# A change to a kernel

A Trainium2 kernel in Tile. Each change is traced through the code before it is run; then its result is given, and at the end why.

## The inputs

The reference program's inputs, by name, type and shape:

~~~text
x: float32 [6250, 128]
src: int32 [100000]
dst: int32 [100000]
edge_type_32: int32 [100000]
node_type_16: int32 [6250]
L0_gnn_Wk: float32 [2, 16, 128, 128]
L0_gnn_Wq: float32 [2, 16, 128, 128]
L0_gnn_Wv: float32 [2, 16, 128, 128]
L0_gnn_Wa: float32 [2, 16, 128, 128]
L0_gnn_Watt: float32 [2, 8, 32, 16, 16]
L0_gnn_Wmsg: float32 [2, 8, 32, 16, 16]
L0_gnn_pri: float32 [2, 8, 32]
L0_gnn_skip: float32 [2, 16]
L0_gnn_ln_g: float32 [2, 128]
L0_gnn_ln_b: float32 [2, 128]
L0_gnn_ff_w: float32 [128, 128]
L0_gnn_ff_b: float32 [128]
~~~

## The kernel

This version passes the check below. Parts that the changes do not touch are left out, as marked.

~~~python
from contextlib import ExitStack
import concourse.bass as bass
import concourse.tile as tile
from concourse import mybir
from concourse.bass import ds
from concourse.masks import make_identity
from concourse._compat import with_exitstack
F32 = mybir.dt.float32
BF16 = mybir.dt.bfloat16
I32 = mybir.dt.int32
U32 = mybir.dt.uint32
AF = mybir.ActivationFunctionType
ALU = mybir.AluOpType
AX = mybir.AxisListType
PSUM = bass.MemoryType.PSUM
DRAM = bass.MemoryType.DRAM
P = 128
J = 17
BIG = 1.0e30
LN_EPS = 1e-5
SB = 4
NC = 4
# ... lines 23 to 28 stand in the diff
MIXED_SLOTS = (42, 20, 16, 14, 9)
OWN, REST = 26, 2
AHEAD = 4
def windows_of_types(n, pad, types, width):
# ... lines 33 to 35 left out
    for t in range(1, types):
# ... lines 37 to 39 left out
        low.append(max(0, int((mean - 5.0 * dev) // P) * P))
        high.append(int(mean + 5.0 * dev) + 1)
    assert n / types + pad + 5.0 * math.sqrt(n / types) <= width
# ... lines 43 to 45 left out
def kernel_body(
    ctx: ExitStack,
    tc: tile.TileContext,
    x: bass.AP,
    src: bass.AP,
    dst: bass.AP,
    etype: bass.AP,
    ntype: bass.AP,
    Wk: bass.AP,
    Wq: bass.AP,
    Wv: bass.AP,
    Wa: bass.AP,
    Watt: bass.AP,
    Wmsg: bass.AP,
    pri: bass.AP,
    skip: bass.AP,
    ln_g: bass.AP,
    ln_b: bass.AP,
    ff_w: bass.AP,
    ff_b: bass.AP,
    out: bass.AP,
):
    nc = tc.nc
    N, D = out.shape
    NP = x.shape[0]
    NT = NP // P
    EC = src.shape[1]
    NCH = EC // J
    L, TY, _, _ = Wk.shape
    _, H, RT, HS, _ = Watt.shape
    HP = H // 2
    TG = RT // 16
    TC = TY // NC
    LOW = bins_of_degrees(P * EC / N)
    CB, MB = len(OWN_SLOTS), len(MIXED_SLOTS)
    KB = list(OWN_SLOTS) * NC + list(MIXED_SLOTS)
    NB = len(KB)
# ... lines 83 to 88 stand in the diff
    NO = [sum(KB[:b]) for b in range(NB)]
    RK = (KB[TOP] - OWN) // REST
    assert KB[TOP] == OWN + RK * REST and RK * REST * H <= P and REST == 2
    PAD = P * EC + P
    STB0 = 4
    NEAR = 64
    assert D == P and H * HS == D and H == 8 and HS == 16 and EC % J == 0 and NP > N and L == 2
    assert max(KB) * H + P <= 512 and max(KB) <= P and min(KB) >= CH and NR >= NP and NB <= P and TY == NC * TC
    WIN = SB * P
    LO, HI, NS = windows_of_types(N, NP - N, TY, WIN)
    assert NS <= NT
    WC = max(HI[t] - LO[t] for t in range(TY)) + WIN
    WB = -(-WC // P)
    assert AHEAD <= SB and AHEAD <= TY and WC >= SB * P
    keep = ctx.enter_context(tc.tile_pool(name="keep", bufs=1))
    wts = ctx.enter_context(tc.tile_pool(name="wts", bufs=1))
    dram = ctx.enter_context(tc.tile_pool(name="dram", bufs=1, space=DRAM))
    tabs = [dram.tile([(NR if l else NP) * RT, 2 * D], F32, name=f"tab{l}") for l in range(L)]
    kvs = dram.tile([PAD, 1], I32, name="kvs")
    typed = dram.tile([NB, P], BF16, name="typed")
    hqx = dram.tile([NR, 3 * D], F32, name="hqx")
    hqd, xrd = hqx[:, :2 * D], hqx[:, 2 * D:]
    qrd = dram.tile([NR, D], F32, name="qrd")
    ident = keep.tile([P, P], F32, name="ident")
    make_identity(nc, ident)
    ell = keep.tile([P, KS], I32, name="ell")
    neg = keep.tile([P, sum(KB)], BF16, name="neg")
    rows_of = keep.tile([P, P], F32, name="rows_of")
    node_of = keep.tile([P, P], F32, name="node_of")
    nth = keep.tile([P, RK], F32, name="nth")
    degr = keep.tile([P, NB], F32, name="degr")
# ... lines 120 to 126 stand in the diff
    deepest = keep.tile([1, 1], I32, name="deepest")
    tyr = keep.tile([NB, P], BF16, name="tyr")
    all_rows = keep.tile([NB, P], BF16, name="all_rows")
    nc.vector.memset(all_rows, 1.0)
    wkqv = wts.tile([P, 3, TY, D], F32, name="wkqv")
    wqa = wts.tile([P, 2, TY, D], F32, name="wqa")
    wq0, wa = wqa[:, 0], wqa[:, 1]
    bd = wts.tile([P, 2, RT, 2 * HS], F32, name="bd")
# ... lines 135 to 145 stand in the diff
    assert 2 * RT <= P and H * HS * HS == 2 * RT * 2 * HS
    def load_by_type(l, queue):
        puts = [queue.dma_start(
            by_type[i * RT:(i + 1) * RT].rearrange("t (h c) -> t h c", h=H),
            w[l].rearrange("h t d e -> t h (d e)")) for i, w in enumerate((Watt, Wmsg))]
        return puts + [queue.dma_start(prit, pri[l].unsqueeze(1).to_broadcast([H, HS, RT]))]
    def turned(ps):
        for i in range(2):
            for e in range(HS):
                nc.tensor.transpose(
                    ps[i][:, e * RT:(e + 1) * RT],
                    by_type[i * RT:(i + 1) * RT].rearrange("t (c e) -> t c e", e=HS)[:, :, e],
                    ident[i * RT:(i + 1) * RT, i * RT:(i + 1) * RT])
        return [p[:, :HS * RT].rearrange("p (e t) -> p t e", e=HS) for p in ps]
    def spread_edge_weights(by_e):
        nc.vector.tensor_scalar(prit, prit, 1.0 / float(HS) ** 0.5, None, op0=ALU.mult)
        for a in range(2):
            nc.vector.scalar_tensor_tensor(
                bdk[:, :, a * HS:(a + 1) * HS], by_e[0], pair_of[:, a:a + 1],
                prit.unsqueeze(2).to_broadcast([P, RT, HS]), op0=ALU.mult, op1=ALU.mult)
# ... lines 166 to 169 left out
    def load_first():
        for t0, t1 in ((0, AHEAD), (AHEAD, TY)):
            for i, w in enumerate((Wk, Wv)):
                nc.scalar.dma_start(wkqv[:, i, t0:t1], w[0, t0:t1].rearrange("t d o -> d t o"))
    def load_next(queue):
# ... lines 175 to 183 stand in the diff
    def superblocks(n):
        k = -(-n // SB)
        for c in range(k):
            yield n * c // k, n * (c + 1) // k - n * c // k
    def superblocks_of_slots(many):
# ... lines 189 to 196 left out
        def sums(cut):
            at = [sum(cut[:j]) for j in range(len(cut))]
            return [(i0, k) for i0, k in zip(at, cut)]
        return min((sums(cut) for cut in cuts(len(many), -(-len(many) // SB))),
                   key=lambda of: max(sum(many[i0:i0 + k]) for i0, k in of))
# ... lines 202 to 229 left out
    on = On()
# ... lines 231 to 239 left out
        for _ in linear_steps(pool, types, ntb, hT, n, outs):
# ... lines 241 to 243 left out
        some = 2 if len(types) > TC else TC
# ... lines 245 to 253 left out
    def linear_of(pool, nps, types, ntb, hT, n, w):
        types = list(types)
        some, ps = 2 if len(types) > TC else TC, None
        for t0 in range(0, len(types), some):
            xms = list(masked(pool, types[t0:t0 + some], ntb, hT, n))
# ... lines 259 to 270 left out
            on.tensor.transpose(tr[:, i * P:(i + 1) * P], src_of(i), ident)
        return tr
    def table_block(pool, ps_pool, kT, vT, i, share, bufs, store, take=None, spare=None):
# ... lines 274 to 280 stand in the diff
                    pt = spare(made // 3) if spare and made % 3 == 0 else None
                    if pt is None:
                        pt = ps_pool.tile([P, SB * P], F32, name="tb")
# ... lines 284 to 287 left out
                    c0 = half * D + hp * 2 * HS
                    to = st[:, :, c0:c0 + 2 * HS]
# ... lines 290 to 294 left out
            store(tg, st)
# ... lines 296 to 335 left out
    tp = prep.enter_context(tc.tile_pool(name="tp", bufs=2))
# ... lines 337 to 354 left out
    half = wide // 2
# ... lines 356 to 359 left out
    above = pp.tile([P, P], F32, name="above")
    nc.vector.tensor_scalar(above, colf, rowf, None, op0=ALU.is_gt)
# ... lines 362 to 379 left out
    nc.vector.tensor_reduce(firstmost, toward, axis=AX.X, op=ALU.max)
# ... lines 381 to 383 left out
    nc.vector.tensor_scalar(ahead, ahead_f, float(NP - 1), None, op0=ALU.min)
    xa = tp.tile([P, SB, D], F32, name="xg", bufs=2)
    for e in range(AHEAD):
        nc.gpsimd.indirect_dma_start(
            out=xa[:, e, :], out_offset=None, in_=x,
            in_offset=bass.IndirectOffsetOnAxis(ap=ahead[:, e:e + 1], axis=0))
# ... lines 390 to 392 left out
    sums_t = tp.tile([P, 4, SB * P * 2], F32, name="sums_t", tag="st", bufs=STB0)[:, :, :wide]
    cnt_t, run_t, at_t, got_t = (sums_t[:, i] for i in range(4))
    ahead_rows = pp.tile([P, TG, AHEAD], I32, name="ahead_rows")
    for tg in range(TG):
        nc.vector.tensor_scalar(ahead_rows[:, tg], ahead_f, float(TG), float(tg),
# ... lines 398 to 404 left out
    c_pss = [tnb.tile([P, SB * P], F32, name="tb") for _ in range(2)]
    b_pss = [tnb.tile([P, SB * P], F32, name="tb") for _ in range(2)]
    for m, pss in ((ones_b, c_pss), (upto_b, b_pss)):
        for h, ps in enumerate(pss):
            nc.tensor.matmul(ps[:, :half], m, ty1f[:, h * half:(h + 1) * half],
                             start=True, stop=True)
# ... lines 411 to 417 stand in the diff
    def put0(st, rows_of_piece):
        put = nc.gpsimd.indirect_dma_start(
            out=tabs[0].rearrange("(n t) c -> n (t c)", t=16),
            out_offset=bass.IndirectOffsetOnAxis(ap=rows_of_piece, axis=0),
            in_=st.rearrange("p t c -> p (t c)"), in_offset=None,
            bounds_check=NP * TG - 1, oob_is_err=False)
        for other in tables0:
            tc.declare_no_dep(put.ins, other.ins, reason="rows of other nodes")
        tables0.append(put)
# ... lines 427 to 440 left out
    def ahead_steps():
# ... lines 442 to 445 left out
        for _ in rest:
            yield
            break
        for e in range(AHEAD):
            def store(tg, st, e=e):
                put0(st, ahead_rows[:, tg, e:e + 1])
# ... lines 452 to 456 left out
        for _ in range(n):
            next(ahead_work, None)
    for i in range(2):
        takes.append(tp.tile([P, 16, 2 * D], F32, name="st", bufs=STB0))
# ... lines 461 to 494 left out
    for c0, i0 in enumerate(cuts[:3]):
# ... lines 496 to 547 left out
    nc.vector.scalar_tensor_tensor(kvi, srci, float(RT), eti, op0=ALU.mult, op1=ALU.add)
# ... lines 549 to 553 left out
    for tg in range(TG):
# ... lines 555 to 597 left out
        nc.tensor.matmul(pre_ps, above, deg, start=True, stop=True)
# ... lines 599 to 632 left out
    def degrees(got):
# ... lines 634 to 644 left out
        at = sums[:, 3 * NEAR:5 * NEAR].rearrange("p (a c) -> p a c", a=2)
# ... lines 646 to 655 left out
        whole = pp.tile([P, NEAR], I32, name="whole")
# ... lines 657 to 700 left out
    with tc.If(unsorted > 0):
        found = []
        for _ in degrees_any(found):
# ... lines 704 to 708 left out
        with tc.For_i(0, EC, 1) as j:
# ... lines 710 to 720 left out
            same = pp.tile([P, P], F32, name="same")
# ... lines 722 to 736 left out
            spare = pp.tile([P, 1], F32, name="spare")
# ... lines 738 to 757 left out
    with tc.manual_schedule(engines={mybir.EngineType.Pool, *engines}):
        def rank_order():
# ... lines 760 to 795 left out
            many, upto, placed, limits = (sums[:, i] for i in range(4))
# ... lines 797 to 894 left out
            for n, (i0, k) in enumerate(superblocks(NT)):
# ... lines 896 to 911 left out
                told.append((i0, k, ol, ov))
# ... lines 913 to 915 left out
            meta = pp.tile([P, 4, NB], F32, name="meta")
            nc.vector.tensor_copy(meta, say_ps)
            nc.vector.tensor_copy(start, meta[:, 1])
            nc.vector.tensor_copy(degr, meta[:, 2])
            nc.vector.tensor_scalar(nonempty, degr, 0.0, None, op0=ALU.is_gt)
            gap = pp.tile([P, NB], F32, name="gap")
            nc.vector.tensor_scalar(gap, meta[:, 0], 0.0, None, op0=ALU.is_equal)
# ... lines 923 to 929 left out
            nc.vector.tensor_tensor_scan(upto, ones[:, :NB], gaps[:, 1], float(N + 1),
                                         op0=ALU.mult, op1=ALU.add)
            nc.vector.tensor_tensor(upto, upto, gaps[:, 1], op=ALU.subtract)
            nc.vector.tensor_tensor(upto, upto, gaps[:, 0], op=ALU.add)
            nc.vector.tensor_tensor(gap, gap, upto, op=ALU.mult)
# ... lines 935 to 941 stand in the diff
                                    op0=ALU.add, op1=ALU.min)
            ty_ps = pps.tile([NB, P], F32, name="ps")
            nc.tensor.transpose(ty_ps, meta[:, 3], ident)
# ... lines 945 to 949 left out
            beside = limits_of(meta, full, rest_at)
            stored = []
            for i0, k in superblocks(NB):
                for b in range(i0, i0 + k):
                    nc.gpsimd.indirect_dma_start(
                        out=ell[:, KO[b]:KO[b] + (OWN if b == TOP else KB[b])], out_offset=None,
                        in_=kvs[:],
                        in_offset=bass.IndirectOffsetOnAxis(ap=start[:, b:b + 1], axis=0))
# ... lines 958 to 962 left out
                if stored:
                    nc.sync.dma_start(*stored.pop())
                xr = tp.tile([P, SB, D], F32, name="xr")
                for i in range(k):
                    nc.gpsimd.indirect_dma_start(
                        out=xr[:, i, :], out_offset=None, in_=x,
# ... lines 969 to 981 left out
        def limits_of(meta, full, rest_at):
# ... lines 983 to 985 left out
            many = pp.tile([P, 1], I32, name="many_rows")
# ... lines 987 to 1015 left out
            at = pp.tile([P, 1], I32, name="rest_at")
# ... lines 1017 to 1059 left out
        held = {}
# ... lines 1061 to 1087 left out
        def linears0(got, t):
            b0, b1, _ = spans(t)
# ... lines 1090 to 1092 left out
            at = nc.values_load(shift_t[0:1, t:t + 1], engines=engines, min_val=0,
# ... lines 1094 to 1133 left out
        for n, _ in enumerate(ahead_work):
# ... lines 1135 to 1137 left out
        for _ in first:
            pass
        nc.sync.dma_start(wq0, Wq[0].rearrange("t d o -> d t o"))
        nc.sync.dma_start(wa, Wa[0].rearrange("t d o -> d t o"))
        for t in range(TY):
            b0, _, b1 = spans(t)
            beside = linears0(got, t + 1) if t + 1 < TY else iter(())
            if t + 2 < TY:
                fetch(t + 2)
            for b in range(b0, b1):
                def store(tg, st, b=b):
                    put0(st, rows1[:, tg, b:b + 1])
                share = (1, 3) if stage in ("gathers", "done") else ()
                for half, _ in enumerate(table_block(tp, tnb, *got[t], b - b0, share, STB0, store)):
                    next(beside, None)
                    stage = next(ranking, "done")
            for _ in beside:
                pass
        for _ in ranking:
            pass
    prep.close()
    def arm(fast):
        puts = []
# ... lines 1161 to 1168 stand in the diff
        nc.vector.memset(eps, LN_EPS)
        nps = ctx2.enter_context(tc.tile_pool(name="nps", bufs=2 if fast else 5, space=PSUM))
        turn = [0]
        if fast:
            assert max(OWN, *KB[:TOP], *KB[TOP + 1:]) * H <= 2 * D
        tps = ctx2.enter_context(tc.tile_pool(name="tps", bufs=4 if fast else 3, space=PSUM))
        hold, standing = ctx2.enter_context(ExitStack()), {}
        def stand(**tiles):
            hold.close()
            standing.clear()
            if tiles:
                pool = hold.enter_context(tc.tile_pool(name="hold", bufs=1, space=PSUM))
                standing.update((name, pool.tile(shape, F32, name=name))
                                for name, shape in tiles.items())
        sbs = []
        if fast:
            mixed = [(NC * CB + i0, k, range(TY)) for i0, k in superblocks(MB)]
            evenly = sorted(superblocks_of_slots(OWN_SLOTS),
                            key=lambda at: sum(OWN_SLOTS[at[0]:at[0] + at[1]]))
            for c in range(NC):
# ... lines 1189 to 1192 left out
                    cut += [(i0, 2) for i0 in range(SB - 2, 1, -2)] + [(1, 1), (0, 1)]
                sbs += [(c * CB + i0, k, range(c * TC, (c + 1) * TC)) for i0, k in cut]
                sbs += mixed[c:c + 1]
            assert len(mixed) < NC
# ... lines 1197 to 1203 stand in the diff
                .to_broadcast([P, k * P]))
            return ntb
        def types_made(i0, k):
            by = npl.tile([NB, SB, P], BF16, name="by")
            on.vector.tensor_tensor(by[:, :k], tyr.unsqueeze(1).to_broadcast([NB, k, P]),
                                    ident[:NB, i0:i0 + k].unsqueeze(2).to_broadcast([NB, k, P]),
                                    op=ALU.mult)
            yield
            ps = nps.tile([P, SB * P], F32, name="nb")
# ... lines 1213 to 1219 stand in the diff
            hr = npl.tile([P, SB, D], F32, name="hr", bufs=3 if fast else 1)
            nc.sync.dma_start(hr[:, :k], rows(of, i0, k))
            return hr
        def q_rows(ps, k, q):
            qT = npl.tile([P, SB * P], F32, name="qT", tag="th")
# ... lines 1225 to 1229 left out
        def queries0(got, i0, k, types):
            hr = old_rows(xrd, i0, k)
            if fast:
                ntb = yield from types_made(i0, k)
                yield
            else:
                ntb = types_of(i0, k)
            hT = transposed(nps, lambda i: hr[:, i, :], k)
            yield
            ps = yield from linear_of(npl, nps, types, ntb, hT, k * P, wq0)
            yield
            q = ep.tile([P, SB, D], F32, name="q")
# ... lines 1242 to 1248 stand in the diff
            yield
        def edges(l):
            stand(acc=[P, SB * P], wq=[P, SB * P])
            queries = queries1 if l else queries0
            got, work, pieces, idle, closing = [], [], [], [0.0], []
            for _ in queries(got, *sbs[0]):
                pass
            def spread(work, gen, steps, slots):
                work.append([gen, steps / slots, 0.0])
            def tick(n):
                if late and not pieces:
# ... lines 1260 to 1263 left out
                for of in (work, pieces):
                    if of and not (of is pieces and closing):
                        w = of[0]
                        w[2] += w[1] * n
                        while w[2] >= 1.0:
                            w[2] -= 1.0
                            if next(w[0], of) is of:
                                of.pop(0)
                                break
            def rush(of, gen):
                while any(w[0] is gen for w in of):
                    for _ in of.pop(0)[0]:
# ... lines 1276 to 1283 left out
            def query(s, i):
                at = (2 + turn[0] % 2) * D
# ... lines 1286 to 1293 left out
            def finished(s, i, chunks, kvt, a, sums, den, part=None):
                i0, k, _ = sbs[s]
# ... lines 1296 to 1301 left out
                if i0 + i == TOP:
                    rest, chunks = kvt[-1], chunks[:-1]
# ... lines 1304 to 1331 left out
                on.vector.tensor_reduce(to, w[:, j0:j1].rearrange("p k h -> p h k"),
                                        axis=AX.X, op=ALU.add)
# ... lines 1334 to 1382 left out
                on.vector.tensor_reduce(sums[:, i, :], acc.rearrange("p k c -> p c k"),
                                        axis=AX.X, op=ALU.add)
# ... lines 1385 to 1387 left out
                if i == k - 1 and (part is None or carried):
                    spread(work, nodes(l, *sbs[s], sums, den, *got[s][1:], lambda gen: table(s, gen)),
                           (42 if l else 33) + (0 if len(sbs[s][2]) == TC else 13 if l else 41),
                           room(s))
            def asking(s):
                if l == 0 and mixed(s + 1):
                    return 26
                return 0.5 * GB[sbs[s][0]]
            def room(s):
                then = min(s + 1, len(sbs) - 1)
                if l or mixed(s):
                    return slots(then) - 0.5 * GB[sbs[then][0]]
                if s + 2 >= len(sbs):
                    return 0.5 * (slots(then) - 0.5 * GB[sbs[then][0]])
                return slots(then) - max(18, asking(then)) + 8
            def mixed(s):
                return l == 0 and s < len(sbs) and len(sbs[s][2]) > TC
            tables = {}
            def pace(s):
                return max(PIECE, 0.9 * slots(s + 2) / (TG * sbs[s][1]))
            def table(s, gen):
                if gen is None:
                    if s - 2 in tables:
                        rush(pieces, tables[s - 2])
# ... lines 1412 to 1418 stand in the diff
                if s + 1 < len(sbs):
                    asked = queries(got, *sbs[s + 1])
                    spread(work, asked, 24 if mixed(s + 1) else 11 if l == 0 else 8, asking(s))
                sums = ep.tile([P, SB, D], F32, name="sums")
                den = ep.tile([P, SB, H], F32, name="den")
                for i in range(k):
                    b = i0 + i
                    K = KB[b]
                    a = ep.tile([P, max(KB), H], F32, name="a")
                    own = OWN if b == TOP else K
                    chunks = [(j, min(j + CH, own)) for j in range(0, own, CH)]
                    if b == TOP:
                        chunks.append((OWN, OWN + REST))
# ... lines 1432 to 1438 stand in the diff
                            if i + 1 < k:
                                then.append(query(s, i + 1))
                            elif asked and (end or work == [] or all(w[0] is not asked
                                                                     for w in work)):
                                rush(work, asked)
                                then.append(query(s + 1, 0))
                    cut = 0
                    if b == sbs[-1][0] + sbs[-1][1] - 1:
                        cut = (K - 2 * CH) // CH
                        assert cut > 0 and (K + 1) * H <= 2 * D and K < max(KB)
                    for j0, j1 in chunks:
# ... lines 1450 to 1456 stand in the diff
                            get = nc.gpsimd.indirect_dma_start(
                                out=kv[:, j - j0, :], out_offset=None, in_=tabs[l][:],
                                in_offset=bass.IndirectOffsetOnAxis(ap=ell[:, at:at + 1], axis=0))
                            gathered[0] = True
# ... lines 1461 to 1464 left out
                            elif at == KO[sbs[0][0]]:
                                for load in load_next(nc.sync):
                                    after(load, get, "the first table goes first")
                        kk = kv[:, :c, :D]
                        rest = b == TOP and j0 == OWN
                        if rest:
                            moved(rows_of, got[s][0][:, i, :], kv[:, 2, :D])
                        of = kv[:, 2, :D] if rest else q
# ... lines 1473 to 1476 left out
                        to = (kv[:, 3, D:D + c * H].rearrange("p (k h) -> p k h", h=H) if rest
                              else a[:, j0:j1, :])
                        nc.vector.tensor_reduce(to, kk.rearrange("p k (h d) -> p k h d", h=H),
                                                axis=AX.X, op=ALU.add)
                        if rest:
                            nc.vector.tensor_tensor(
                                kv[:, 3, :RK * c * H].rearrange("p (r c) -> p r c", r=RK),
                                nth.unsqueeze(2).to_broadcast([P, RK, c * H]),
                                kv[:, 3, D:D + c * H].unsqueeze(1).to_broadcast([P, RK, c * H]),
                                op=ALU.mult)
                        if cut and len(kvt) == cut:
                            for _ in before:
                                pass
                            before = finished(s, i, chunks[:cut], kvt[:cut], a, sums, den,
# ... lines 1491 to 1496 left out
                    for _ in before:
                        pass
                    if not then:
                        step(end=True)
# ... lines 1501 to 1506 stand in the diff
            for n, _ in enumerate(before):
                if n >= 4:
                    more(pieces)
            stand(spare0=[P, SB * P], spare1=[P, SB * P])
            while results:
                put_out(*results.pop(0)[1])
            while work or pieces or late:
                if late and not pieces:
                    later()
                more(work)
                for _ in range(1 if work else 3):
                    more(pieces)
            stand()
            while results:
                put_out(*results.pop(0)[1])
        def normalized(acc, den, i0, k):
            rd = ep.tile([P, SB, H], F32, name="rd")
            on.vector.reciprocal(rd[:, :k], den[:, :k])
            yield
            on.vector.tensor_tensor(
# ... lines 1527 to 1533 stand in the diff
                rd[:, :k].rearrange("p i h -> p (i h)").unsqueeze(2).to_broadcast([P, k * H, HS]),
                op=ALU.mult)
            return hag
# ... lines 1537 to 1544 left out
        def rstd_of(mv, k, ends=True):
            rs = npl.tile([P, SB], F32, name="rs")
            using_functions(on.scalar.activation(rs[:, :k], mv[:, :k, 1], AF.Ln, bias=eps))
            v = npl.tile([P, SB], F32, name="v")
            on.vector.tensor_scalar(v[:, :k], mv[:, :k, 1], LN_EPS, -0.5, op0=ALU.add, op1=ALU.mult)
            yield
            root = on.scalar.activation(rs[:, :k], rs[:, :k], AF.Exp, scale=-0.5)
# ... lines 1552 to 1554 left out
            t = npl.tile([P, SB], F32, name="t")
            on.vector.tensor_tensor(t[:, :k], rs[:, :k], rs[:, :k], op=ALU.mult)
# ... lines 1557 to 1559 left out
            on.vector.scalar_tensor_tensor(rs[:, :k], t[:, :k], 1.5, rs[:, :k],
                                           op0=ALU.add, op1=ALU.mult)
            yield
            return rs
        def stats(mv, what, k):
            bn = npl.tile([P, SB, 6], F32, name="bn")
# ... lines 1566 to 1568 left out
            for i in range(k):
                on.vector.bn_aggr(mv[:, i, :], bn[:, i])
            yield
        def rest_of_f(k, xr):
            f = nps.tile([P, SB * P], F32, name="nb")
            to = f[:, :k * P].rearrange("p (i d) -> p i d", i=k)
            on.tensor.matmul(to, one_row, ffb.unsqueeze(1).to_broadcast([1, k, D]),
                             start=True, stop=False)
            on.tensor.matmul(to, ident, xr[:, :k], start=False, stop=False)
            return f
        def nodes(l, i0, k, types, sums, den, ntb, hr, table):
# ... lines 1580 to 1586 stand in the diff
            yield
            y = yield from linear_of(npl, nps, types, ntb, hT, n, wa)
            yield
            th = npl.tile([P, SB * P], F32, name="th")
            functions_from("natural_log_exp_and_others", using_functions(
                on.scalar.activation(th[:, :n], y[:, :n], AF.Tanh, scale=0.5)))
            hb = npl.tile([P, SB, D], F32, name="hb")
            for i in range(k):
                on.scalar.activation(hb[:, i, :], hr[:, i, :], AF.Copy,
# ... lines 1596 to 1602 left out
            hq = npl.tile([P, SB, 2, D], F32, name="hs")
            hs = hq[:, :, 0]
            mv = npl.tile([P, SB, 2], F32, name="mv")
            for i in range(k):
                on.vector.scalar_tensor_tensor(
                    hs[:, i, :], t2[:, i * P:(i + 1) * P], alpha[:, l, i0 + i:i0 + i + 1],
                    hb[:, i, :], op0=ALU.mult, op1=ALU.add)
            yield
# ... lines 1611 to 1621 stand in the diff
                xr = old_rows(xrd, i0, k)
            f = rest_of_f(k, xr) if last and final else None
            hT = transposed(nps, lambda i: hs[:, i, :], k)
            yield
            if not last:
                if fast and i0 == sbs[0][0]:
                    spread_edge_weights(turned(
                        [tps.tile([P, SB * P], F32, name="tb") for _ in range(2)]))
                if fast and len(types) > TC:
                    h2 = npl.tile([P, SB * P], F32, name="h2", tag="hb")
# ... lines 1632 to 1635 left out
                    for js in ((0, 1), (2,)):
                        outs += [nps.tile([P, SB * P], F32, name="nb") for _ in js]
                        for t0 in range(0, TY, 2):
                            xms = list(masked(npl, types[t0:t0 + 2], ntb, h2, n))
                            yield
                            for t, xm in xms:
                                for j in js:
                                    on.tensor.matmul(outs[j][:, :n], wkqv[:, j, t, :], xm[:, :n],
                                                     start=(t == 0), stop=(t == TY - 1))
                            yield
                        for j in js[:2 - js[0]]:
                            to = npl.tile([P, SB * P], F32, name=f"kvT{j}", bufs=2)
# ... lines 1648 to 1678 left out
                if not final:
                    table(pieces_of(i0, k, outs[0], outs[1]))
                return
            h2 = npl.tile([P, SB * P], F32, name="h2", tag="th")
# ... lines 1683 to 1686 left out
            for i in range(k):
                s = slice(i * P, (i + 1) * P)
                on.tensor.matmul(f[:, s], h2[:, s], ffw, start=False, stop=(i == k - 1))
            yield
            yield from stats(mv, lambda i: f[:, i * P:(i + 1) * P], k)
            rs = yield from rstd_of(mv, k)
            o = npl.tile([P, SB * P], F32, name="o", tag="kvT0", bufs=2).rearrange(
                "p (i d) -> p i d", i=SB)
            for i in range(k):
                on.vector.tensor_scalar(o[:, i, :], f[:, i * P:(i + 1) * P], mv[:, i, 0:1],
                                        rs[:, i:i + 1], op0=ALU.subtract, op1=ALU.mult)
                if fast and not final:
                    results.append([7 + 2 * i, (o, i0, i)])
                else:
                    put_out(o, i0, i)
        late, gathered = [], [False]
        def later():
            for what in late:
# ... lines 1705 to 1716 stand in the diff
                for other in puts:
                    tc.declare_no_dep(put.ins, other.ins, reason="rows of other nodes")
                puts.append(put)
        def spare(n):
            return standing.get(f"spare{n % 2}")
        def pieces_of(i0, k, kT, vT, final=False):
            def steps(gen):
                for _ in gen:
                    for _ in range(2):
# ... lines 1726 to 1735 stand in the diff
            b = i0 + i
            put = nc.gpsimd.indirect_dma_start(
                out=out, out_offset=bass.IndirectOffsetOnAxis(ap=node[:, b:b + 1], axis=0),
                in_=o[:, i, :], in_offset=None, bounds_check=N - 1, oob_is_err=False)
            if fast:
                for other in outs_put:
                    tc.declare_no_dep(put.ins, other.ins, reason="rows of other nodes")
                outs_put.append(put)
        def edges_any(l):
            with tc.tile_pool(name="sp", bufs=1) as sp:
                if l == 0:
                    for i0, k, types in sbs:
                        got = []
                        for _ in queries0(got, i0, k, types):
# ... lines 1750 to 1764 left out
                with tc.For_i(0, rounds, 1):
                    for b in range(NB):
# ... lines 1767 to 1770 left out
                        kv = sp.tile([P, 2 * D], F32, name="skv", bufs=2)
# ... lines 1772 to 1780 left out
                        nc.vector.tensor_reduce(a, kv[:, :D].rearrange("p (h d) -> p h d", h=H),
                                                axis=AX.X, op=ALU.add)
# ... lines 1783 to 1810 left out
        if not fast:
            for i0, k in superblocks(NT):
                n = k * P
                hr = old_rows(x, i0, k)
                nti4 = npl.tile([P, SB * P], I32, name="nti4")
# ... lines 1816 to 1818 left out
                outs = [nps.tile([P, SB * P], F32, name="nb") for _ in range(2)]
                typed_linear(npl, range(TY), nti4, hT, n, [(outs[j], wkqv[:, j]) for j in range(2)])
                for j in range(2):
                    to = npl.tile([P, SB * P], F32, name=f"kvT{j}", bufs=2)
                    nc.scalar.copy(to[:, :n], outs[j][:, :n])
                    outs[j] = to
                for i in range(k):
                    def store(tg, st, b=i0 + i):
                        nc.sync.dma_start(
                            tabs[0].rearrange("(n g t) c -> g n (t c)", g=TG, t=16)[
                                tg, b * P:(b + 1) * P, :],
                            st.rearrange("p t c -> p (t c)"))
                    for _ in table_block(ep, tps, outs[0], outs[1], i, (), STB, store):
                        pass
        for l in range(L):
            if l == 0:
                if not fast:
                    load_next(nc.scalar)
# ... lines 1837 to 1843 stand in the diff
                edges_any(l)
    full = nc.values_load(over[0:1, 0:1], min_val=0, max_val=1)
    with tc.If(full < 1) as cmp:
# ... lines 1847 to 1852 left out
_WEIGHTS = ['Wk', 'Wq', 'Wv', 'Wa', 'Watt', 'Wmsg', 'pri', 'skip', 'ln_g', 'ln_b', 'ff_w', 'ff_b']
def _padded(a, shape, fill):
    import numpy as _np
    a = _np.asarray(a)
    out = _np.full(shape, fill, a.dtype)
    out.reshape(-1)[:a.size] = a.reshape(-1)
    return out
def kernel(**inputs):
# ... lines 1861 to 1863 left out
    n, d = inputs["x"].shape
    e = inputs["src"].shape[0]
# ... lines 1866 to 1878 left out
    for name, a in given.items():
        arrays[f"in_{name}_dram"] = a
        args.append(nc.dram_tensor(f"in_{name}_dram", a.shape, mybir.dt.from_np(a.dtype),
                                   kind="ExternalInput").ap())
    args.append(nc.dram_tensor("out_0_dram", (n, d), F32, kind="ExternalOutput").ap())
# ... lines 1884 to 1887 left out
~~~

## The check

Each version is built for the chip and then run in the instruction-level simulator with its race detector on. The run must end, and the outputs must be finite and agree with the reference within bounds. A version can fail by a data race, a semaphore race, a deadlock, NaN or inf, wrong values, a read of memory that it has not written, or a refusal by the build. The simulator fills memory that was never written with NaN and refuses most reads of bytes that still belong to an earlier tile. Tile gives a tile its slot at its first write; tiles of one tag take their slots in the order in which the code first writes them, while other ready work may be reordered; a deadlock over slots is found when the kernel is built.

## Change 1, to the kernel above

~~~diff
--- before.py
+++ after.py
@@ -23,6 +23,7 @@
 BINS = P // NC
 CH = 4
 PIECE = 6
+RING = 10
 def bins_of_degrees(lam):
     return max(0, int(lam - 3.0 * lam ** 0.5))
 OWN_SLOTS = (25, 21, 19, 18, 17, 16, 15, 15, 14, 12, 11)
@@ -83,6 +84,7 @@
     MIXED0 = NC * CB * P
     NR = NB * P
     TOP = NC * CB
+    LAST = TOP - CB
     GB = [OWN + REST if b == TOP else KB[b] for b in range(NB)]
     KO = [sum(GB[:b]) for b in range(NB)]
     KS = sum(GB)
@@ -120,7 +122,7 @@
     nonempty = keep.tile([P, NB], F32, name="nonempty")
     start = keep.tile([P, NB], I32, name="start")
     node = keep.tile([P, NB], I32, name="node")
-    row2 = keep.tile([P, TG, NB], I32, name="row2")
+    row2 = keep.tile([P, TG], I32, name="row2")
     alpha = keep.tile([P, L, NB], F32, name="alpha")
     beta = keep.tile([P, L, NB], F32, name="beta")
     over = keep.tile([1, 1], I32, name="over")
@@ -135,11 +137,10 @@
     bdk, bdv = bd[:, 0], bd[:, 1]
     pair_of = wts.tile([P, 2], F32, name="pair_of")
     prit = wts.tile([P, RT], F32, name="prit")
-    gt = wts.tile([P, L, D], F32, name="gt")
-    bt = wts.tile([P, L, D], F32, name="bt")
-    ffw = wts.tile([P, D], F32, name="ffw")
-    ffb = wts.tile([1, D], F32, name="ffb")
-    one_row = wts.tile([1, P], F32, name="one_row")
+    gbt = wts.tile([P, 2, D], F32, name="gbt")
+    assert TY >= 5 and L == 2
+    gt, bt = (gbt[:, 0], wq0[:, 0]), (gbt[:, 1], wq0[:, 1])
+    ffw, ffb, one_row = wq0[:, 2], wq0[0:1, 3], wq0[0:1, 4]
     def load_typed(to, w, queue=nc.scalar):
         return queue.dma_start(to, w.rearrange("t d o -> d t o"))
     by_type = bd.rearrange("p a t c -> p (a t c)")
@@ -175,9 +176,13 @@
         return [load_typed(wkqv[:, i], w[1], queue) for i, w in enumerate((Wk, Wv, Wq))] + \
             load_by_type(1, queue)
     def load_later():
-        for l in range(L):
-            nc.sync.dma_start(gt[:, l], ln_g[l:l + 1, :].to_broadcast([P, D]))
-            nc.sync.dma_start(bt[:, l], ln_b[l:l + 1, :].to_broadcast([P, D]))
+        load_norm(0)
+    def load_norm(l):
+        nc.sync.dma_start(gt[l], ln_g[l:l + 1, :].to_broadcast([P, D]))
+        nc.sync.dma_start(bt[l], ln_b[l:l + 1, :].to_broadcast([P, D]))
+    def load_last():
+        load_typed(wa, Wa[1])
+        load_norm(1)
         nc.sync.dma_start(ffw, ff_w)
         nc.sync.dma_start(ffb, ff_b.unsqueeze(0))
         nc.vector.memset(one_row, 1.0)
@@ -274,7 +279,7 @@
         made = 0
         for tg in range(TG):
             tt = slice(tg * 16, (tg + 1) * 16)
-            st = take() if take else pool.tile([P, 16, 2 * D], F32, name="st", bufs=bufs)
+            st = take(tg) if take else pool.tile([P, 16, 2 * D], F32, name="st", bufs=bufs)
             for half, (yT, bd) in enumerate(((kT, bdk), (vT, bdv))):
                 for hp in range(HP):
                     made += 1
@@ -411,7 +416,7 @@
     by_e = turned([tnb.tile([P, SB * P], F32, name="tb") for _ in range(2)])
     pair_i = pp.tile([P, 1], I32, name="pair_i")
     takes = []
-    def take():
+    def take(_):
         takes.append(takes.pop(0))
         return takes[-1]
     tables0 = []
@@ -935,7 +940,8 @@
             nc.vector.tensor_tensor(meta[:, 0], meta[:, 0], gap, op=ALU.add)
             nc.vector.tensor_scalar(node, meta[:, 0], -1.0, None, op0=ALU.add)
             for tg in range(TG):
-                nc.vector.tensor_scalar(row2[:, tg], meta[:, 0], float(TG), float(tg - TG),
+                nc.vector.tensor_scalar(row2[:, tg:tg + 1], meta[:, 0, LAST:LAST + 1], float(TG),
+                                        float(tg - TG),
                                         op0=ALU.mult, op1=ALU.add)
             some = pp.tile([P, NB], I32, name="some")
             nc.vector.tensor_scalar(some, meta[:, 0], -1.0, float(NP - 1),
@@ -1161,8 +1167,8 @@
         stream.clear()
         if fast:
             on.hold()
-        outs_put, results = [], []
-        STB = 3 if fast else 2
+        outs_put, results, asked1 = [], [], []
+        STB = 2 if fast else 1
         ep = ctx2.enter_context(tc.tile_pool(name="ep", bufs=2))
         npl = ctx2.enter_context(tc.tile_pool(name="npl", bufs=1))
         eps = npl.tile([P, 1], F32, name="eps")
@@ -1197,7 +1203,7 @@
         else:
             sbs = [(i0, k, range(TY)) for i0, k in superblocks(NB)]
         def types_of(i0, k):
-            ntb = npl.tile([P, SB * P], BF16, name="ntb", bufs=4)
+            ntb = npl.tile([P, SB * P], BF16, name="ntb", bufs=3)
             nc.sync.dma_start(
                 ntb[:, :k * P],
                 typed.rearrange("b p -> (b p)")[i0 * P:(i0 + k) * P].unsqueeze(0)
@@ -1213,7 +1219,7 @@
             on.tensor.matmul(ps[:, :k * P], all_rows, by[:, :k].rearrange("b i p -> b (i p)"),
                              start=True, stop=True)
             yield
-            ntb = npl.tile([P, SB * P], BF16, name="ntb", bufs=4)
+            ntb = npl.tile([P, SB * P], BF16, name="ntb", bufs=3)
             on.scalar.copy(ntb[:, :k * P], ps[:, :k * P])
             return ntb
         def old_rows(of, i0, k):
@@ -1242,7 +1248,10 @@
             yield from q_rows(ps, k, q[:, :k])
             got.append((q, ntb, (hr, None)))
         def queries1(got, i0, k, types):
-            hq = ep.tile([P, SB, 3, D], F32, name="hq", tag="st", bufs=STB)
+            if not asked1:
+                hqs = ep.tile([P, 5, SB, 3, D], F32, name="hqs", tag="st", bufs=STB)
+                asked1.extend(hqs[:, i] for i in range(5))
+            hq = asked1.pop(0)
             nc.sync.dma_start(hq[:, :k].rearrange("p i a d -> p i (a d)"), rows(hqx, i0, k))
             ntb = yield from types_made(i0, k)
             got.append((hq[:, :, 1], ntb, (hq[:, :, 0], hq[:, :, 2])))
@@ -1412,7 +1421,7 @@
                 else:
                     tables[s] = gen
                     spread(pieces, gen, 4, PIECE - 1 if s + 4 >= len(sbs) else pace(s))
-            before = iter(())
+            before, many = iter(()), 0
             q = query(0, 0)
             for s, (i0, k, types) in enumerate(sbs):
                 asked = None
@@ -1432,7 +1441,7 @@
                     kvt = []
                     then = []
                     def steps():
-                        for _ in range(2 if s + 2 >= len(sbs) else 1):
+                        for _ in range(2 if s + 2 >= len(sbs) or many > RING - 3 else 1):
                             step()
                     def step(end=False):
                         if next(before, then) is then and not then:
@@ -1450,7 +1459,7 @@
                         c = j1 - j0
                         if b == sbs[-1][0] + sbs[-1][1] - 1 and j1 > K - 2 * CH:
                             closing.append(b)
-                        kv = ep.tile([P, CH, 2 * D], F32, name="kv", bufs=12)
+                        kv = ep.tile([P, CH, 2 * D], F32, name="kv", bufs=RING)
                         kvt.append(kv)
                         for j in range(j0, j1):
                             at = KO[b] + j
@@ -1501,6 +1510,7 @@
                     before = finished(s, i, chunks[cut:], kvt[cut:], a, sums, den,
                                       (chunks[cut][0], K) if cut else None)
                     q = then[0] if then else None
+                    many = len(chunks)
             def more(of):
                 if of and next(of[0][0], of) is of:
                     of.pop(0)
@@ -1527,7 +1537,7 @@
                 rd[:, :k], rd[:, :k],
                 nonempty[:, i0:i0 + k].unsqueeze(2).to_broadcast([P, k, H]), op=ALU.mult)
             yield
-            hag = ep.tile([P, SB, D], F32, name="hag", bufs=1)
+            hag = npl.tile([P, SB, D], F32, name="hag", tag="hb")
             on.vector.tensor_tensor(
                 hag[:, :k].rearrange("p i (h d) -> p (i h) d", h=H),
                 acc[:, :k].rearrange("p i (h d) -> p (i h) d", h=H),
@@ -1580,7 +1590,7 @@
             n = k * P
             hr, xr = hr
             last = l == L - 1
-            final = fast and i0 == sbs[-1][0]
+            final = fast and i0 == sbs[-1][0] == LAST
             hag = yield from normalized(sums, den, i0, k)
             yield
             hT = transposed(nps, lambda i: hag[:, i, :], k)
@@ -1611,11 +1621,11 @@
             yield from stats(mv, lambda i: hs[:, i, :], k)
             rs = yield from rstd_of(mv, k, not last)
             for i in range(k):
-                on.vector.scalar_tensor_tensor(hs[:, i, :], hs[:, i, :], mv[:, i, 0:1], gt[:, l],
+                on.vector.scalar_tensor_tensor(hs[:, i, :], hs[:, i, :], mv[:, i, 0:1], gt[l],
                                                op0=ALU.subtract, op1=ALU.mult)
             yield
             for i in range(k):
-                on.vector.scalar_tensor_tensor(hs[:, i, :], hs[:, i, :], rs[:, i:i + 1], bt[:, l],
+                on.vector.scalar_tensor_tensor(hs[:, i, :], hs[:, i, :], rs[:, i:i + 1], bt[l],
                                                op0=ALU.mult, op1=ALU.add)
             yield
             if last and xr is None:
@@ -1705,12 +1715,13 @@
                 what[0] -= 1
             while late and late[0][0] <= 0:
                 scatter(*late.pop(0)[1])
-        def scatter(tg, st, b):
+        def scatter(at, st):
+            n = st.shape[1]
             put = nc.gpsimd.indirect_dma_start(
-                out=tabs[1].rearrange("(n t) c -> n (t c)", t=16),
-                out_offset=bass.IndirectOffsetOnAxis(ap=row2[:, tg, b:b + 1], axis=0),
+                out=tabs[1].rearrange("(n t) c -> n (t c)", t=n),
+                out_offset=bass.IndirectOffsetOnAxis(ap=at, axis=0),
                 in_=st.rearrange("p t c -> p (t c)"), in_offset=None,
-                **({} if gathered.pop() else dict(bounds_check=NR * TG - 1,
+                **({} if gathered.pop() else dict(bounds_check=NR * RT // n - 1,
                                                   oob_is_err=False)))
             gathered.append(False)
             if fast:
@@ -1726,10 +1737,17 @@
                         later()
                         yield
             for i in range(k):
-                def store(tg, st, b=i0 + i):
-                    late.append([8, (tg, st, b)])
+                b = i0 + i
+                whole = ep.tile([P, RT, 2 * D], F32, name="st", bufs=STB)
+                def half(tg, whole=whole):
+                    return whole[:, tg * 16:(tg + 1) * 16]
+                def store(tg, st, b=b, whole=whole):
+                    if final:
+                        late.append([8, (row2[:, tg:tg + 1], st)])
+                    elif tg == TG - 1:
+                        late.append([8, (node[:, b:b + 1], whole)])
                 yield from steps(table_block(ep, tps, kT, vT, i, (1, 3) if final else (), STB,
-                                             store, spare=spare))
+                                             store, take=half, spare=spare))
             while late and not fast:
                 later()
         def put_out(o, i0, i):
@@ -1837,7 +1855,7 @@
                     spread_edge_weights(turned(
                         [tps.tile([P, SB * P], F32, name="tb") for _ in range(2)]))
             else:
-                load_typed(wa, Wa[1])
+                load_last()
             if fast:
                 edges(l)
             else:
~~~

### Trace

1. The diff, in order.
 - `RING = 10`, `LAST = TOP - CB`: constants.
 - `row2` shrinks from [P,TG,NB] to [P,TG].
 - `gt`, `bt`, `ffw`, `ffb`, `one_row` lose their tiles; `gbt` [P,2,D] plus slices of `wq0` replace them.
 - `load_later` is split into `load_norm` and `load_last`.
 - `take(tg)` gains an argument.
 - `row2` is computed for column LAST only.
 - `STB` goes 3/2 to 2/1; `ntb` bufs 4 to 3.
 - `hq` becomes a slice of `hqs` [P,5,SB,3,D], tag "st".
 - `kv` bufs 12 to 10, with `many` doubling the steps.
 - `hag` moves to `npl`, tag "hb".
 - `final` also requires `== LAST`.
 - `scatter(at, st)` takes any row width; `pieces_of` uses one `whole` [P,RT,2D] per block.
 - Layer 1 begins with `load_last()`.

2. Constants. `H * HS * HS == 2 * RT * 2 * HS` gives 2048 = 64·RT, so RT=32 and TG=2. CB=11, MB=5, NB=49, TOP=44, LAST=33. The last cut ends in `(0, 1)` and `len(mixed) < NC` puts nothing after c=3, so `sbs[-1]` has i0=33, k=1. `final` is therefore true where it was before, and its only block is LAST.

3. Scatter addresses. The old row was (meta0−1)·TG+tg over 16-row groups. For a whole block, `node` = meta0−1 over `t=32` groups starts at table row node·32, which is where the two old halves started and ended. The bound `NR * RT // n - 1` is NR−1 for n=32 and 2·NR−1 for n=16. The final path uses `row2[:, tg:tg + 1]`, computed from `meta[:, 0, LAST:LAST + 1]` as meta0·2+tg−2, the same number. Both operands are [P,1]. Rows land correctly.

4. Are both halves of `whole` written before its scatter? `take(tg)` returns rows 0–15, then 16–31; `store` appends `whole` only at `tg == TG - 1`, after both passes. In the final case each half is sent after its own pass. The closure binds `b` and `whole` by default arguments; `half` too. The prep caller's `take(_)` accepts the argument. Closed.

5. Can two slots of "st" deadlock in the fast arm? `steps` calls `later()` twice per yield of `table_block`, and an entry waits 8 calls. `spread(pieces, gen, 4, ...)` against `pace`, which divides by TG·k, indicates four steps per tg. Old case: a half is stored, two more halves are filled in the other two slots (8 calls), then the fourth half is first written. New case: block b is stored at its end, block b+1 is filled through two tgs (8 calls), then b+2 is first written. The eighth call comes before b+2's first write, so the scatter of b is emitted first. The margin equals the old one. How the final block's generator is queued is left out, but its `whole` needs only the slot of the block two before it.

6. The slow arm has STB=1: `whole` of block i+1 is written in code before the scatter of block i, which comes after 8 calls. Is that a cycle? The scatter depends on `whole` i and its index, not on i+1. Other ready work may be reordered here, so the scatter can go first. The old slow arm also had its third half written after only four calls, with two slots, under the same scheduling. No cycle is shown.

7. `hqs`: 5·4·3·128·4 = 30,720 bytes, within the 32,768-byte slot. With about 16 superblocks in layer 1, groups are s=0–4, 5–9, 10–14, then the rest. Group three is first written by the query for s=10, issued during s=9, and needs nodes 0–4 finished. `work` is first in first out, so nodes(4) precedes it. At the layer change `while work or pieces or late` emits every scatter of layer 0 before edges(1). Only `:k` of each slice is written, and reads use the same k. Closed.

8. `ntb` with three slots. During s the queue holds asked(s+1), then nodes(s−1); during s+1 it gets asked(s+2), then nodes(s). When ntb(s+2) is first written, nodes(s−1) is already emitted; s, s+1 and s+2 are live. Three suffice for the fast arm. The slow arm's calls are partly left out.

9. `hag` under "hb". `hag` is written, transposed into `hT`, and only then does `hb` take the slot after `linear_of`; `h2` follows `hb` after the `t2` sum. Node generators run one at a time, from `w = of[0]`. The PE transposes that free `hag` precede the scalar writes of `hb` in the code. No cycle.

10. `wq0` reused. Layer 0 reads `gt[0]`, `bt[0]`, both in `gbt`, loaded by `load_norm(0)`. The query weights in `wq0` are read only by `queries0`, all in layer 0. `load_last` writes slices 0–4 in layer 1, where `load_typed(wa, Wa[1])` stood, and Tile orders the write after those reads. `rest_of_f` runs only `if last and final` in print, or on the last-layer path. Layer 1's Wq lives in `wkqv[:, 2]`. `ffb` and `one_row` both start at partition 0, legal matmul operands. `TY >= 5` is asserted. The two arms are exclusive branches and each starts from the prep's load. No stale read.

11. `kv` with ten slots. The gather for chunk n+10 must follow the emission of the last reads of chunk n, since the fast arm holds its order. Chunk counts: K=25 gives 7; TOP gives 7+1=8.
 - After TOP: old, four new chunks fit, so four rounds of steps came before the first reuse; now two fit, but `many > RING - 3` (8 > 7) doubles the steps: two rounds of two, again four.
 - After a 7-chunk block: old, five rounds; now three, single-stepped.
 - After 6 chunks: four rounds instead of six.
 The body of `finished` and the placing of `steps()` are left out, so whether three rounds reach the first release cannot be shown here. TOP's finish has additional work for `rest`, so a plain block should free earlier, which agrees with the threshold. The last block's `cut` drains `before` fully. Open, but no failure shown.

12. Space in the fast arm. Growth: "st" 65,536−49,152 = 16,384. Savings: `kv` 2·4096 = 8192; `row2` 392−8 = 384; norm and ff tiles 3584−1024 = 2560; `ntb` 1024; `hag` 2048; together 14,208. Net +2176 bytes. The slow arm's "st" is unchanged at 32,768. The whole total cannot be formed, and the growth is small.

13. Races on DRAM: `declare_no_dep` covers scatters whose `node` rows are distinct, gap rows being numbered past N by the scan. Gathers of layer 1 still depend on them. An index row of 32 KiB is twice the old; the Trainium skill does not say that this is barred.

14. Weighing. Nothing printed leads to a certain failure. The riskiest new access is the reuse of ten `kv` slots after a 7-chunk block; a slot deadlock is the likeliest failure, then space. The two-slot `whole` is closed by the eight `later()` calls in step 5. The forecast is a pass.

Verdict before the run: it passes the check (chance of passing: 66 in 100).

### Result

The version passed the check. It also gave the right result on a Trainium2 chip.

## Why change 1 passed

A near version deadlocked:

~~~text
DeadlockException: Deadlock detected!
Tile hqs_15309 (needed by I-15653, InstDMACopy from kernel.py::1256) is waiting for a slot of tag 'st' of pool 'ep' (bufs=2); all of that tag's slots are held by hqs_15307, hqs_15308.
Tile kv_16180 (needed by I-16183, InstDMACopy from kernel.py::1467) is waiting for a slot of tag 'kv' (without tag= or offset=, a tile's tag is its name) of pool 'ep' (bufs=10); all of that tag's slots are held by kv_15947, kv_15975, kv_15993, kv_16014, kv_16038, kv_16058, kv_16077, kv_16102, kv_16135, kv_16167.
If the tiles on a line above must be live at the same time, raise bufs= for their tag or give some of them another tag.
[cut]
~~~

From that version to this one:

~~~diff
--- before.py
+++ after.py
@@ -1250,8 +1250,7 @@
         def queries1(got, i0, k, types):
             if not asked1:
-                asked1.extend(ep.tile([P, 5, SB, 3, D], F32, name="hqs", tag="st",
-                                      bufs=STB)[:, i] for i in range(5))
-            asked1.append(asked1.pop(0))
-            hq = asked1[-1]
+                hqs = ep.tile([P, 5, SB, 3, D], F32, name="hqs", tag="st", bufs=STB)
+                asked1.extend(hqs[:, i] for i in range(5))
+            hq = asked1.pop(0)
             nc.sync.dma_start(hq[:, :k].rearrange("p i a d -> p i (a d)"), rows(hqx, i0, k))
             ntb = yield from types_made(i0, k)
~~~

The weakest place is the two-slot tag "st" in layer 1. There `hqs = ep.tile([P, 5, SB, 3, D], F32, name="hqs", tag="st", bufs=STB)` makes one tile, its five slices serve five queries, and `hq = asked1.pop(0)` uses each slice once. The sixth query takes a second tile. The eleventh takes a third, which needs the first tile's last reads. Those lie in the node work of the first five superblocks, already earlier in `work`, so a slot comes free.

The near version called `ep.tile` inside the generator expression given to `asked1.extend`, once per `i`: five tiles, each with room for five slices and only one of them used, for two slots. `asked1.append(asked1.pop(0))` also brought every tile back five queries later. The third query's load therefore waited for `hqs_15309`, while `hqs_15307, hqs_15308` were still owed to the sixth and seventh queries, which stand behind it. The message names exactly these holders.

The waiting `kv_16180` is likely a consequence, since the blocked query holds up the work that would free gathered rows. The rule comes from the message and the code: a slot stays held until its tile's last access, so a tile that still has an access to come cannot give its slot to a tile whose first write must come before that access.

The trace in hindsight. The forecast was right. Step 7 decided the tag that broke the near version. Recounted: 9 even superblocks plus 2 mixed plus 5 from the split last cut give 16, so the tiles serve 0–4, 5–9, 10–14 and 15, and two slots are enough. Steps 5, 11 and 12 also recount: 8 calls, 8 > 7, net 2176 bytes.



Step 11 stayed open over the left-out body of `finished`; the pass settles that ten `kv` slots suffice. Step 5 inferred four steps per `tg` from the `spread` argument, because the yields of `table_block` are left out. Step 8's slow arm also rested on left-out lines. Step 12 formed no total; the build accepted it. The chip result supports step 13 on the 32 KiB rows.

To carry over. When several small tiles of a tag become slices of one larger tile, count how many `tile()` calls really run and when each tile's last slice is read, against `bufs`. A tile that a rotation brings back keeps its slot until its final use.
